# A change to a kernel

A Trainium2 kernel in raw Bass. Each change is traced through the code before it is run; then its result is given, and at the end why.

## The inputs

The reference program's inputs, by name, type and shape:

~~~text
x: float32 [2500, 256]
src: int32 [80000]
dst: int32 [80000]
L0_gnn_W_l: float32 [256, 256]
L0_gnn_W_r: float32 [256, 256]
L0_gnn_b_r: float32 [256]
L0_mix_Wq: float32 [256, 256]
L0_mix_bq: float32 [256]
L0_mix_Wk: float32 [256, 256]
L0_mix_bk: float32 [256]
L0_mix_Wv: float32 [256, 256]
L0_mix_bv: float32 [256]
L0_mix_Wo: float32 [256, 256]
L0_mix_bo: float32 [256]
L0_mix_W1: float32 [256, 1024]
L0_mix_b1: float32 [1024]
L0_mix_W2: float32 [1024, 256]
L0_mix_b2: float32 [256]
L0_mix_ln1_g: float32 [256]
L0_mix_ln1_b: float32 [256]
L0_mix_ln2_g: float32 [256]
L0_mix_ln2_b: float32 [256]
L0_ffn_attention_mask: float32 [8, 1, 1, 512]
L0_ffn_wr: float32 [256, 1]
L0_ffn_br: float32 [1]
L0_ffn_w1: float32 [256, 1024]
L0_ffn_b1: float32 [1024]
L0_ffn_w2: float32 [1024, 256]
L0_ffn_b2: float32 [256]
~~~

## The kernel

This version passes the check below. Parts that the changes do not touch are left out, as marked.

~~~python
import concourse.bass as bass
from concourse import mybir
from contextlib import ExitStack
P = 128
N = 2500
D = 256
DK = D // P
H = 1024
HK = H // P
HEADS = 8
DH = D // HEADS
HPC = P // DH
E = 80000
NT = -(-N // P)
LAST = N - (NT - 1) * P
# ... lines 16 to 18 left out
NW = NT * WPB
WG = 5
GW = NW // WG
TPW = 2
RUN = TPW * P
ER = 64
KEYS = W * NT
WPU = 4
UPB = WPB // WPU
TPU = WPU * TPW
TPH = TPU // 2
OH = 4
EP = 125
EK = E // ER // EP
EPS = 1e-5
# ... lines 34 to 40 stand in the diff
    def __init__(self, n, j=None):
        self.n, self.j, self.par = n, j, n % 2
        self.i = n if j is None else j * 2 + n
        self.half = n // 2 if j is None else j + n // 2
    def back(self, k):
        return Tile(self.n - k, self.j)
    def real(self):
        return self.j is not None or 0 <= self.n < NT
    def done(self, per=1):
        if self.j is None:
# ... lines 51 to 60 left out
def wait(eng, sem, value):
    if not isinstance(value, int) or value > 0:
        eng.wait_ge(sem, value)
# ... lines 64 to 68 left out
class Chain:
    def __init__(self, eng, sem, per, tile=0):
        self.eng, self.sem, self.per, self.base, self.n = eng, sem, per, tile * per, 0
    def __call__(self, ins, met=None):
        self.n += 1
        assert self.n <= self.per
        ins.then_inc(self.sem, 1)
        if met:
            wait_apart(self.eng, self.sem, self.base + self.n, met)
        else:
            self.eng.wait_ge(self.sem, self.base + self.n)
def gps_layer(nc, x, src, dst, w_l, w_r, w_q, w_k, w_v, w_o, w_1, w_2, f_1, f_2, rows, cols, out,
              xq_d, xg_d, w_d, xb_d):
    f32, f16, i32 = mybir.dt.float32, mybir.dt.float16, mybir.dt.int32
    ALU, ACT = mybir.AluOpType, mybir.ActivationFunctionType
    V, G, A, T = nc.vector, nc.gpsimd, nc.scalar, nc.tensor
    NR = len(ROWS)
    ctx = ExitStack()
    with ctx:
        def sb(name, shape, dt=f32):
            return ctx.enter_context(nc.sbuf_tensor(name, shape, dt))
        def over(held, at, shape, dt=f32):
            size, n = {f32: 4, i32: 4, f16: 2}[dt], 1
            for k in shape[1:]:
                n *= k
            end = at + -(-n * size // 4)
            v = held[0:shape[0], at:end].bitcast(dt)[:, 0:n] if dt != f32 else held[0:shape[0], at:end]
            if len(shape) == 3:
                v = v.rearrange("p (a b) -> p a b", a=shape[1])
            if len(shape) == 4:
                v = v.rearrange("p (a b c) -> p a b c", a=shape[1], b=shape[2])
            return v, end
# ... lines 101 to 107 left out
        e_m = sb("e", [P, (DK + 2 * HK) * 2 * P])
# ... lines 109 to 117 left out
        ident = sb("ident", [P, P])
        same_head = sb("same_head", [P, P])
        head_of = sb("head_of", [P, HPC])
        later = sb("later", [P, P])
        iota = sb("iota", [P, P, TPH], f16)
        one16 = sb("one16", [P, 1], f16)
# ... lines 124 to 133 left out
        dlast, at = over(adj_m, 0, [EP, EK, ER], i32)
        e_d, at = over(adj_m, at, [GW, WG, RUN], i32)
        passed, at = over(e_m, 0, [EP, EK, NW], f16)
        e_a, at = over(e_m, 0, [GW, WG, RUN], i32)
        e_b, at = over(e_m, at, [GW, WG, RUN], i32)
        e_c, at = over(e_m, at, [GW, WG, RUN], i32)
# ... lines 140 to 145 left out
        scol = sb("scol", [P, NW * TPW], f16)
        kcol = sb("kcol", [P, NW * TPW], f16)
        blk = sb("blk", [P, 2, 2, WPB * TPW], f16)
        oh_m = sb("oh", [P, OH * (P + KEYS) * TPU // 2])
        oh_s, at = over(oh_m, 0, [P, OH, 2, P * TPH], f16)
        oh_k, at = over(oh_m, at, [P, OH, 2, KEYS * TPH], f16)
        oh_s, oh_k = (oh.rearrange("p u h (n j) -> p u h n j", j=TPH) for oh in (oh_s, oh_k))
        oh_e, _ = over(oh_m, 0, [P, P], f16)
# ... lines 154 to 156 left out
        msg = sb("msg", [P, 2 * D], f16)
# ... lines 158 to 162 left out
        xs, at = over(hid_m, 0, [P, 2, D])
        lo32, at = over(hid_m, at, [P, D])
        xt_s, at = over(hid_m, at, [P, 2, D])
        qp_s, at = over(hid_m, at, [P, 2, D])
        kb, at = over(oh_m, 0, [P, D])
        kmin, at = over(oh_m, at, [P, D])
        kexp, at = over(oh_m, at, [P, D])
        qb, at = over(oh_m, at, [P, D])
        qmin, at = over(oh_m, at, [P, D])
        qexp, at = over(oh_m, at, [P, D])
        kphi, at = over(oh_m, at, [P, 2, D])
        vv, at = over(oh_m, at, [P, 2, DK, P + 1])
        io_m = sb("io", [P, 6 * D])
        wkv, at = over(io_m, 0, [P, DK, 2 * D])
        wq, at = over(io_m, at, [P, DK, D])
        ksum = sb("ksum", [P, DK])
        kvm = sb("kvm", [P, DK, CW])
        qs, at = over(io_m, 0, [P, 2, D])
        xts, at = over(io_m, at, [P, 2, D])
        xin, at = over(io_m, at, [P, 2, D])
# ... lines 183 to 193 left out
        ht, at = over(hid_m, 0, [P, HK, P])
# ... lines 195 to 201 left out
        ves = sb("ves", [P, 3])
        rs = sb("rs", [P, 3])
        cgb = sb("cgb", [P, D])
# ... lines 205 to 213 stand in the diff
        oh_b, at = over(adj_m, at, [P, NT, 2 * NS], f16)
        tok_b, at = over(adj_m, at, [P, NT, 2 * 2 * NS], f16)
# ... lines 216 to 223 stand in the diff
        stok = sb("stok", [P, 2, 2 * NS])
        sidf = sb("sidf", [P, 2 * NS])
        sid = sb("sid", [P, 2 * NS], i32)
        gx2, _ = over(acc_m, 0, [P, 2 * NS, 2 * D])
        x2t, at = over(e_m, 0, [P, DK, 2 * P])
        gt, at = over(e_m, at, [P, 2, HK * 2 * P])
# ... lines 230 to 236 stand in the diff
        pS, pK = (bank[0], bank[1], bank[4]), (bank[2], bank[3], bank[5])
        pF, pR = bank[0:2] + bank[5:7], (bank[7], bank[2])
        names = """const rows_in cols_in wkv_in wq_in w_in dst_in pad vset eset epass cnt idx gat
            var rstd ln xs_ready xn_ready x16 x16c xT xTc KV kvb kc kmin kexp kphi Q qb qmin qexp
            qphi acc kvm cov flag etr ecol tot blkc oh win Aev agg num att atc aggr aggn T1 T1c OG
            og ogc ve1 r1 x1c x1p x1 gxb T2 T2c W1 rel W2 y1 ln2c ve2 r2 z1 x2c x2 ve3 r3 ln3c
            xn2 wsum w base wt wtc wd wrow beats beaten rank sids sidc wsc ybj ranked picked T3 T3c F1 gel F2 yoc yo f_in rint ohb scop
# ... lines 244 to 255 left out
        CH = NT // 4
        x_t = x[0:(NT - 1) * P, :].rearrange("(c p) f -> p c f", p=P)
        dst_r = dst.rearrange("(t e) -> t e", e=ER)
# ... lines 259 to 265 stand in the diff
            part = cols_[:, b * 2 * GW * TPW:(b * 2 + n) * GW * TPW]
            return (part.rearrange("p (g w j) -> p g j w", g=n, j=TPW),
                    banks[b][:, 0:n * GW * TPW].rearrange("p (g j w) -> p g j w", g=n, j=TPW))
        block = ctx.enter_context(nc.Block())
        @block.sync
        def _(sp):
# ... lines 272 to 276 left out
            sp.dma_start(xn[0:LAST, NT - 1, :], x[N - LAST:N, :]).then_inc(s_x[3], 16)
            weights = {2: (wo, w_o), 3: (wl, w_l), 4: (wrr, w_r), NT - 1: (w1, w_1), NT: (w2, w_2),
                       NT + 1: (f1, f_1), NT + 2: (f2, f_2)}
            def store(st):
# ... lines 281 to 288 left out
                if st.j is None and st.n in weights:
# ... lines 290 to 298 left out
            with sp.If(fast == 0):
                sp.wait_ge(s["x16"], NT)
                sp.dma_start(xg_d.rearrange("(c p) f -> p c f", p=P), xn16[:, :, :]).then_inc(s["sx"], 16)
                with sp.Fori(0, ET) as e:
# ... lines 303 to 309 stand in the diff
                        wait(sp, s["num"], t.back(2).done())
                        sp.dma_start(qs[:, t.par, :], xq_d[t.i, :, D:2 * D]).then_inc(s_q[t.par], 16)
                if st.j is None and st.n == 0:
                    q_of(st)
                q_of(t)
                if st.real():
                    if st.back(2).real():
                        wait_apart(sp, s["OG"], st.back(2).done(), (s["flag"], 1))
                        wait_apart(sp, s["og"], st.back(2).done(), (s["flag"], 1))
                    sp.dma_start(xts[:, st.par, :], xq_d[st.i, :, 0:D]).then_inc(s_xt[st.par], 16)
                    if st.j is None and st.n == NT - 1:
                        sp.dma_start(xin[0:LAST, st.par, :], x[N - LAST:N, :]).then_inc(s_xi[st.par], 16)
# ... lines 322 to 324 left out
                if t3.real():
# ... lines 326 to 328 left out
                    if t3.j is None and t3.n == NT - 1:
                        sp.dma_start(out[N - LAST:N, :], pair[1][0:LAST, :]).then_inc(s_os[t3.par], 16)
# ... lines 331 to 341 stand in the diff
                sp.wait_ge(s_sc[u], 16 * NS)
        @block.gpsimd
        def _(pool):
            link = Chain(pool, s["const"], NCONST)
# ... lines 346 to 349 left out
            G.memset(one16[:, :], 1.0).then_inc(s["eset"], 1)
            link(G.memset(minus_half[:, :], -0.5))
            link(G.memset(ident[:, :], 0.0))
            link(G.affine_select(out=ident[:, :], in_=ident[:, :], compare_op=ALU.not_equal, fill=1.0, base=0,
                                 pattern=[[-1, P]], channel_multiplier=1))
            for u in range(2):
                link(G.memset(vv[:, u, :, P:P + 1], 1.0))
# ... lines 357 to 365 left out
            link(G.memset(ones[:, :], 1.0))
            link(G.memset(scale_lo[:, :], LO))
            link(G.iota(iota[:, :, :], pattern=[[1, P], [0, TPH]], base=0, channel_multiplier=0,
                        allow_small_or_imprecise_dtypes=True))
            link(G.memset(same_head[:, :], 0.0))
            link(G.memset(head_of[:, :], 0.0))
            link(G.memset(later[:, :], 1.0))
            link(G.affine_select(out=later[:, :], in_=later[:, :], compare_op=ALU.is_gt, fill=0.0, base=0,
                                 pattern=[[1, P]], channel_multiplier=-1))
            link(G.iota(tok[:, :, 0], pattern=[[0, NT]], base=0, channel_multiplier=1,
                        allow_small_or_imprecise_dtypes=True))
            link(G.iota(tok[:, :, 1], pattern=[[1, NT]], base=0, channel_multiplier=0,
# ... lines 378 to 385 stand in the diff
                r = slice(h * DH, (h + 1) * DH)
                link(G.memset(same_head[r, r], 1.0))
                link(G.memset(head_of[r, h:h + 1], 1.0))
            link(G.memset(acc[:, :, :], 0.0))
            link(G.memset(dacc[:, :], 0.0))
            pool.wait_ge(s["rows_in"], 16)
            link(G.tensor_tensor(cgb[:, :], row["bg"], row["c2"], ALU.add))
            assert link.n == link.per
            with pool.Fori(0, NT) as t:
                c16 = Chain(pool, s["x16c"], 2, t)
                wait_apart(pool, s["xn_ready"], t + 1, (s["var"], 1))
                xt = xn[:, bass.ds(t, 1), :].rearrange("p a f -> p (a f)")
                hi = xn16[:, bass.ds(t, 1), 0:D].rearrange("p a f -> p (a f)")
                lo = xn16[:, bass.ds(t, 1), D:2 * D].rearrange("p a f -> p (a f)")
                c16(G.tensor_copy(hi, xt), met=(s["var"], 1))
                c16(G.tensor_tensor(lo32[:, :], xt, hi, ALU.subtract), met=(s["var"], 1))
                G.tensor_tensor(lo, lo32[:, :], scale_lo[:, :].broadcast_to([P, D]), ALU.mult).then_inc(s["x16"], 1)
# ... lines 403 to 410 left out
            def norm_tail(st):
# ... lines 412 to 417 left out
                if t1.real():
                    pool.wait_ge(s["ve1"], t1.done())
                    G.tensor_tensor(rs[:, 0:1], ves[:, 0:1], minus_half[:, 0:1], ALU.pow).then_inc(s["r1"], 1)
                    pool.wait_ge(s["og"], t1.done())
# ... lines 422 to 424 left out
                    G.tensor_tensor(x1a[:, :], x1a[:, :], row["g1"], ALU.mult).then_inc(s["x1p"], 1)
# ... lines 426 to 429 left out
                if t2.real():
# ... lines 431 to 433 left out
                    G.tensor_tensor(z1[:, :], z1[:, :], row["g2"], ALU.mult).then_inc(s["x2c"], 1)
# ... lines 435 to 438 left out
            pool.wait_ge(s["const"], NCONST)
# ... lines 440 to 455 left out
        def _(act):
# ... lines 457 to 460 left out
            act.dma_start(rowt[:, :], rows.partition_broadcast(P)).then_inc(s["rows_in"], 16)
            act.wait_ge(s["cols_in"], 16)
            def qkv(st):
                t = st.back(1)
                if t.real():
                    act.wait_ge(s["xT"], t.done())
                    wait(act, s["Q"], t.back(2).done())
                    if t.j is not None or t.n >= 2:
                        act.wait_ge(s_st[t.par], t.half * 16)
                    A.activation(xt_s[:, t.par, :], pT[t.par][:, 0:D], ACT.Copy).then_inc(s["xTc"], 1)
                t = st.back(2)
                if t.real():
                    act.wait_ge(s["Q"], t.done())
                    wait(act, s["qphi"], t.back(1).done())
                    for m in range(DK):
                        i = A.activation(qb[:, m * P:(m + 1) * P], pQ[t.par][:, m * P:(m + 1) * P], ACT.Identity,
# ... lines 477 to 480 left out
                    A.activation(kexp[:, :], kmin[:, :], ACT.Exp).then_inc(s["kexp"], 1)
                    act.wait_ge(s["qmin"], t.done())
                    A.activation(qexp[:, :], qmin[:, :], ACT.Exp).then_inc(s["qexp"], 1)
            steps(act, NT + 2, qkv)
            for b in range(3):
# ... lines 486 to 491 stand in the diff
                    wait(act, s["num"], a.back(2).done())
                A.activation(adj[:, a.par, :, w * WPU * W:(w + 1) * WPU * W],
                             pW[w % 2][:, 0:WPU * KEYS].rearrange("p (d c) -> p c d", c=NT), ACT.Copy).then_inc(s["Aev"], 1)
            def mix(st):
                a, t1, t2 = st, st.back(1), st.back(2)
                if t2.real():
# ... lines 498 to 503 stand in the diff
                def relu(half):
                    act.wait_ge(s["W1"], t2.i * 2 + half + 1)
                    for m in range(half * HK // 2, (half + 1) * HK // 2):
                        i = A.activation(ht[:, m, :], pH[half][:, (m % 4) * P:(m % 4 + 1) * P], ACT.Relu,
# ... lines 508 to 512 left out
                if t1.real():
                    act.wait_ge(s["T1"], t1.done())
                    wait(act, s["OG"], t1.back(1).done())
                    A.activation(at_t[:, :, :].rearrange("p k q -> p (k q)"), pX[:, :], ACT.Copy).then_inc(s["T1c"], 1)
                if t2.real():
                    relu(1)
                if a.real():
                    adj_out(a, 2)
                if a.real():
# ... lines 522 to 533 stand in the diff
                for m in range(HK):
                    if m % 2 == 0:
                        act.wait_ge(s["F1"], q * HK // 2 + m // 2 + 1)
                    if m == 0:
                        wait(act, s["F2"], (q - 1) * 2)
                    i = A.activation(gt[:, q % 2, m, :], pF[m // 2][:, m % 2 * 2 * P:(m % 2 + 1) * 2 * P],
# ... lines 540 to 543 left out
        def _(dve):
            link = Chain(dve, s["vset"], 40)
            V.memset(xn[LAST // 32 * 32:P, NT - 1, :], 0.0).then_inc(s["pad"], 1)
            dve.wait_ge(s["dst_in"], 16)
            link(V.tensor_copy(dlastf[:, :], dlast[:, :, ER - 1]))
# ... lines 549 to 552 left out
            for q in range(4):
# ... lines 554 to 556 left out
                if q in (0, 3):
                    lot = slice(0, CH) if q == 0 else slice(CH, NT)
                    link(i)
                    for c in range(lot.start, lot.stop):
                        i = V.bn_aggr(mv[:, c, :], stats[:, c, :])
                    link(i)
                    V.tensor_scalar(ve[:, lot], mv[:, lot, 1], EPS, None, ALU.add).then_inc(s["var"], 1)
# ... lines 564 to 569 left out
            def sources():
                dve.wait_ge(s["gat"], 16 * 2 * WG)
                link(V.tensor_scalar(e_c[:, :, :], e_a[:, :, :], 7, None, ALU.logical_shift_right))
                link(V.tensor_scalar(e_d[:, :, :], e_a[:, :, :], P - 1, None, ALU.bitwise_and))
            def edge_keys():
                link(V.tensor_copy(e_f[0], e_d[:, :, :]))
                for g in range(WG):
                    i = V.tensor_scalar(e_f[3][:, g, :], e_b[:, g, :], float(NT), key0[:, g:g + 1], ALU.mult, ALU.add)
                link(i)
            def count_found():
                link(V.tensor_tensor(e_f[3], e_f[3], e_c[:, :, :], ALU.add))
                link(V.tensor_scalar(e_f[1], e_f[3], 0.0, None, ALU.is_ge))
                V.scalar_tensor_tensor(out=e_f[2].rearrange("p a b -> p (a b)"),
                                       in0=e_f[3].rearrange("p a b -> p (a b)"), scalar=float(KEYS),
                                       in1=e_f[1].rearrange("p a b -> p (a b)"),
                                       op0=ALU.is_lt, op1=ALU.mult, accum_out=cov[:, :]).then_inc(s["cov"], 1)
            edge_work = {0: sources, 1: edge_keys, NT - 1: count_found}
            def qkv(st):
                if st.real():
# ... lines 589 to 593 left out
                    V.tensor_scalar(xs[:, t.par, :], xt, m, r, ALU.subtract, ALU.mult).then_inc(s["xs_ready"], 1)
                    V.tensor_scalar(xt, xt, m, r, ALU.subtract, ALU.mult).then_inc(s["xn_ready"], 1)
                    if t.j is None and t.n == 0:
# ... lines 597 to 628 left out
            dve.wait_ge(s["const"], NCONST)
# ... lines 630 to 648 left out
            with dve.If(fast == 0):
                V.memset(dcol[:, :], 0.0).then_inc(s["sacc"], 1)
                dve.wait_ge(s["sacc"], 1)
                with dve.Fori(0, ET) as e:
                    dve.wait_ge(s["sdst"], (e + 1) * 16)
                    V.tensor_copy(dcol[:, :], didx[:, :]).then_inc(s["sc"], 1)
                    with dve.Fori(0, NT) as b:
# ... lines 656 to 665 left out
                        V.tensor_tensor(db, pN[:, 0:1], db, ALU.add).then_inc(s["sc"], 1)
# ... lines 667 to 683 left out
            def heads_and_mean(t):
# ... lines 685 to 694 left out
                V.tensor_tensor(at_in[:, 2:4, :].rearrange("p k (h f) -> p k h f", h=HPC),
                                state[:, :, 0:P].rearrange("p k (h f) -> p k h f", h=HPC),
                                den[:, 1, :].rearrange("p (k h) -> p k h", k=DK).unsqueeze(3).broadcast_to(
                                    [P, DK, HPC, DH]), ALU.mult).then_inc(s["att"], 1)
                dve.wait_ge(s["agg"], t.done())
                lk(V.tensor_tensor(agg1[:, :], pG[:, 0:D], acc[:, bass.ds(t.i, 1), :].rearrange("p a f -> p (a f)"),
                                   ALU.add))
                V.scalar_tensor_tensor(out=agg1[:, :], in0=pG[:, D:2 * D], scalar=1 / LO, in1=agg1[:, :],
                                       op0=ALU.mult, op1=ALU.add).then_inc(s["aggr"], 1)
                dve.wait_ge(s["aggr"], t.done())
                lk(V.tensor_scalar(at_in[:, 0:2, :].rearrange("p k f -> p (k f)"), agg1[:, :], deg[:, 2:3], None,
                                   ALU.mult))
# ... lines 707 to 710 left out
            def after_attention(t):
                lk = Chain(dve, s["ogc"], 4, t.i)
                dve.wait_ge(s["OG"], t.done())
                V.tensor_tensor(r1[:, :], pN[:, 0:D], row["bo"], ALU.add).then_inc(s["ogc"], 1)
                dve.wait_ge(s_xi[t.par], (t.half + 1) * 16)
                wait(dve, s["gxb"], t.back(1).done())
                V.tensor_tensor(gx[:, :], pN[:, D:2 * D], xin[:, t.par, :], ALU.add).then_inc(s["og"], 1)
# ... lines 718 to 721 left out
            def norm1(t):
                dve.wait_ge(s["r1"], t.done())
                wait(dve, s["x1"], t.back(1).done())
                V.tensor_scalar(x1a[:, :], r1[:, :], mvs[:, 0, 0:1], rs[:, 0:1], ALU.subtract, ALU.mult).then_inc(s["x1c"], 1)
            def after_ff(t):
                lk = Chain(dve, s["ln2c"], 3, t.i)
# ... lines 728 to 735 left out
            def norm2(t):
                dve.wait_ge(s["r2"], t.done())
                wait(dve, s["x2"], t.back(1).done())
                V.tensor_scalar(z1[:, :], r2[:, :], mvs[:, 1, 0:1], rs[:, 1:2], ALU.subtract, ALU.mult).then_inc(s["z1"], 1)
            def stats3(t):
                lk = Chain(dve, s["ln3c"], 2, t.i)
                dve.wait_ge(s["x2"], t.done())
                statistics(lk, 2, x2[:, :], s["ve3"])
            def norm3(t):
                dve.wait_ge(s["r3"], t.done())
                wait(dve, s["base"], t.back(2).done())
                if t.j is not None or t.n >= 2:
                    dve.wait_ge(s_bs[t.par], t.half * 16)
                    dve.wait_ge(s_os[t.par], t.half * 16)
                V.tensor_scalar(xb[:, t.par, 0:D], x2[:, :], mvs[:, 2, 0:1], rs[:, 2:3], ALU.subtract, ALU.mult).then_inc(s["xn2"], 1)
                dve.wait_ge(s["xn2"], t.done())
                V.tensor_tensor_reduce(out=yb[:, :], in0=xb[:, t.par, 0:D], in1=row["wr"], scale=1.0, scalar=0.0,
# ... lines 753 to 760 stand in the diff
                    one_hots(a, 3)
                if t3.real():
                    stats3(t3)
# ... lines 764 to 767 left out
                if a.real():
                    for w in range(5, UPB):
                        one_hots(a, w)
# ... lines 771 to 776 stand in the diff
                if b.real():
                    one_hots(b, 0)
                if t2.real():
                    norm2(t2)
# ... lines 781 to 818 stand in the diff
            V.tensor_scalar(ranki[:, 1, :], ranki[:, 0, :], P - 1, None, ALU.bitwise_and)
            ri(V.tensor_scalar(ranki[:, 2, :], ranki[:, 0, :], 7, None, ALU.logical_shift_right))
            ri(V.tensor_copy(rankh[:, :, :], ranki[:, 1:3, :]))
# ... lines 822 to 826 left out
            V.tensor_tensor(tok_b[:, :, :, :], oh_b[:, :, :].unsqueeze(2).broadcast_to([P, NT, 2, 2 * NS]),
                            tok[:, :, :].unsqueeze(3).broadcast_to([P, NT, 2, 2 * NS]), ALU.mult).then_inc(s["ohb"], 1)
            dve.wait_ge(s["picked"], 1)
            sl = Chain(dve, s["sidc"], 2)
            sl(V.tensor_copy(stok[:, :, :].rearrange("p a b -> p (a b)"), pY[:, 0:4 * NS]))
            sl(V.scalar_tensor_tensor(out=sidf[:, :], in0=stok[:, 1, :], scalar=float(P), in1=stok[:, 0, :],
                                      op0=ALU.mult, op1=ALU.add))
            V.tensor_scalar(sid[:, :], sidf[:, :], float(N - 1), None, ALU.min).then_inc(s["sids"], 1)
            for q in range(NS):
                wk = Chain(dve, s["wsc"], 1, q)
                dve.wait_ge(s_gx[q], 32)
                wait(dve, s["yo"], 2 * q)
                for u in range(2):
                    if u:
                        dve.wait_ge(s["ybj"], 2 * q + 1)
                    i = V.tensor_tensor_reduce(out=yb[:, :], in0=gx2[:, 2 * q + u, 0:D], in1=row["wr"], scale=1.0,
                                               scalar=0.0, op0=ALU.mult, op1=ALU.add, accum_out=ws[:, 0, u:u + 1])
# ... lines 844 to 846 left out
                for u in range(2):
# ... lines 848 to 852 left out
                    V.scalar_tensor_tensor(out=yo[:, u, :], in0=yo[:, u, :], scalar=ws[:, 1, u:u + 1],
                                           in1=gx2[:, c, D:2 * D], op0=ALU.mult, op1=ALU.add).then_inc(s["yo"], 1)
        @block.tensor
        def _(pe):
            pe.wait_ge(s["epass"], 1)
            for g in range(WG):
                for k in range(EK):
                    i = T.matmul(pT[0][0:GW, g:g + 1], passed[:, k, g * GW:(g + 1) * GW], one16[0:EP, :],
# ... lines 861 to 866 left out
            def transpose_edges(b):
                for g in range(2 * b, min(2 * b + 2, WG)):
                    for j in range(TPW):
                        for bk, e in ((pS[b], e_a), (pK[b], e_d)):
                            col = (g % 2 * TPW + j) * GW
                            i = T.transpose(bk[:, col:col + GW], e[:, g, j * P:(j + 1) * P].bitcast(f32),
                                            ident[0:GW, 0:GW])
                i.then_inc(s["etr"], 1)
            def edges_found():
                pe.wait_ge(s["cov"], 1)
                pe.wait_ge(s["const"], NCONST)
                pe.wait_ge(s["qb"], NT)
                pe.wait_ge(s["kvb"], NT)
                T.matmul(pQ[0][:, 0:1], ones[0:GW, :], cov[:, :], start=True, stop=True).then_inc(s["tot"], 1)
                transpose_edges(0)
                transpose_edges(1)
            def qkv(st):
                if st.j is None and st.n == NT + 2:
                    edges_found()
                t = st.back(1)
                if t.real():
                    pe.wait_ge(s["xs_ready"], t.done())
                    wait(pe, s["xTc"], t.back(2).done())
                    for k in range(DK):
                        i = T.transpose(pT[t.par][:, k * P:(k + 1) * P], xs[:, t.par, k * P:(k + 1) * P], ident[:, :])
                    i.then_inc(s["xT"], 1)
                t = st.back(2)
                if t.real():
                    pe.wait_ge(s["xTc"], t.done())
                    wait(pe, s["kvb"], t.back(2).done())
                    for k in range(DK):
                        i = T.matmul(pKV[t.par][:, :], xt_s[:, t.par, k * P:(k + 1) * P], wkv[:, k, :],
# ... lines 899 to 901 left out
                    for m in range(DK):
                        for k in range(DK):
                            i = T.matmul(pQ[t.par][:, m * P:(m + 1) * P], wq[:, k, m * P:(m + 1) * P],
# ... lines 905 to 907 left out
                if t.real():
                    r = LAST if t.j is None and t.n == NT - 1 else P
                    pe.wait_ge(s["kphi"], t.done())
                    for k in range(DK):
                        i = T.matmul(pAcc[k][:, 0:P + 1], kphi[0:r, t.par, k * P:(k + 1) * P], vv[0:r, t.par, k, :],
                                     start=(t.j is None and t.n == 0), stop=(t.j is None and t.n == NT - 1))
# ... lines 914 to 921 left out
            with pe.If(fast == 0):
                with pe.Fori(0, ET) as e:
                    wait_apart(pe, s["sg"], (e + 1) * 16, (s["flag"], 1))
                    with pe.Fori(0, NT) as b:
                        pe.wait_ge(s["soh"], e * NT + b + 1)
                        T.matmul(pG[:, :], oh_e[:, :], msg[:, :], start=True, stop=True)
                        T.matmul(pN[:, 0:1], oh_e[:, :], one16[:, :], start=True, stop=True).then_inc(s["smm"], 1)
# ... lines 929 to 931 left out
            def window(a, w):
                pe.wait_ge(s["oh"], a.i * UPB + w + 1)
                if w >= 2 or a.j is not None or a.n > 0:
                    pe.wait_ge(s["Aev"], a.i * UPB + w - 1)
                for v in range(WPU):
                    for j in range(TPW):
                        h, e = divmod(v * TPW + j, TPH)
# ... lines 939 to 944 stand in the diff
                        i = T.matmul(pH[m // 4][:, (m % 4) * P:(m % 4 + 1) * P], w_sb[:, k, m * P:(m + 1) * P],
                                     xt[:, k, :], start=(k == 0), stop=(k == DK - 1))
                    if m % 4 == 3:
                        i.then_inc(out_sem, 1)
            def from_hidden(w_sb, h, in_sem, t, out_sem):
                for m in range(HK):
                    pe.wait_ge(in_sem, t.i * 2 + m // 4 + 1)
                    i = T.matmul(pY[:, 0:D], h[:, m, :], w_sb[:, m, :], start=(m == 0), stop=(m == HK - 1))
                i.then_inc(out_sem, 1)
            def mix(st):
                a, t1, t2 = st, st.back(1), st.back(2)
                if t2.real():
                    pe.wait_ge(s["x1"], t2.done())
                    wait(pe, s["T1c"], t2.done())
                    for k in range(DK):
                        i = T.transpose(pX[:, k * P:(k + 1) * P], x1[:, t2.par, k * P:(k + 1) * P], ident[:, :])
# ... lines 961 to 963 left out
                    window(a, 1)
                if t2.real():
# ... lines 966 to 971 stand in the diff
                    wait(pe, s["T2c"], t1.back(1).done())
                    for k in range(4):
                        i = T.transpose(pX[:, k * P:(k + 1) * P], at_in[:, k, :], ident[:, :])
# ... lines 975 to 978 left out
                if t1.real():
                    pe.wait_ge(s_xt[t1.par], (t1.half + 1) * 16)
                    for k in range(DK):
                        T.matmul(pN[:, D:2 * D], xts[:, t1.par, k * P:(k + 1) * P], wrr[:, k, :], start=(k == 0),
                                 stop=False)
                    pe.wait_ge(s["T1c"], t1.done())
                    for k in range(DK):
                        T.matmul(pN[:, D:2 * D], at_t[:, k, :], wl[:, k, :], start=False, stop=(k == DK - 1))
                    for k in range(DK):
                        i = T.matmul(pN[:, 0:D], at_t[:, 2 + k, :], wo[:, k, :], start=(k == 0), stop=(k == DK - 1))
# ... lines 989 to 995 left out
                if a.real():
                    window(a, 6)
                    window(a, 7)
                    wait(pe, s["og"], a.back(1).done())
                    pe.wait_ge(s_q[a.par], (a.half + 1) * 16)
                    for k in range(DK):
# ... lines 1002 to 1007 stand in the diff
                    i.then_inc(s["agg"], 1)
                    for c in range(NT):
                        i = T.matmul(pN[:, DK * CW:DK * CW + 1], adj[:, a.par, c, :], one16[:, :], start=(c == 0),
# ... lines 1011 to 1028 stand in the diff
                r = min(P, N - c * P)
# ... lines 1030 to 1036 stand in the diff
            pe.wait_ge(s["aggr"], NT)
            pe.wait_ge(s["f_in"], 16 * 2)
            def second_layer(q):
                for u in range(2):
                    wait(pe, s["yoc"], 2 * (q - 1) + u + 1)
                    for m in range(HK):
                        if u == 0 and m % 2 == 0:
                            pe.wait_ge(s["gel"], q * HK // 2 + m // 2 + 1)
                        i = T.matmul(pR[u][:, 0:D], gt[:, q % 2, m, u * P:(u + 1) * P], f2[:, m, :],
                                     start=(m == 0), stop=(m == HK - 1))
                    i.then_inc(s["F2"], 1)
            for q in range(NS):
                pe.wait_ge(s_gx[q], 32)
                wait(pe, s["T3c"], q)
                for k in range(DK):
                    for u in range(2):
                        i = T.transpose(pX[:, (k * 2 + u) * P:(k * 2 + u + 1) * P],
                                        gx2[:, 2 * q + u, k * P:(k + 1) * P], ident[:, :])
# ... lines 1055 to 1058 left out
                for m in range(HK):
                    if m % 2 == 0:
                        wait(pe, s["gel"], (q - 1) * HK // 2 + m // 2 + 1)
                    for k in range(DK):
                        i = T.matmul(pF[m // 2][:, m % 2 * 2 * P:(m % 2 + 1) * 2 * P], f1[:, k, m * P:(m + 1) * P],
# ... lines 1064 to 1067 left out
def kernel(**inputs):
# ... lines 1069 to 1077 left out
    cols = [m["bq"].reshape(-1, P).T, m["b1"].reshape(-1, P).T, f["b1"].reshape(-1, P).T]
    given = [
        ("x", a["x"]), ("src", a["src"]), ("dst", a["dst"]), ("w_l", g["W_l"].T), ("w_r", g["W_r"].T),
# ... lines 1081 to 1089 left out
    args.append(nc.dram_tensor("out_0", (N, D), mybir.dt.float32, kind="ExternalOutput").ap())
    args.append(nc.dram_tensor("xq_d", (NT, P, 2 * D), mybir.dt.float32, kind="Internal").ap())
    args.append(nc.dram_tensor("xg_d", (NT * P, 2 * D), mybir.dt.float16, kind="Internal").ap())
    args.append(nc.dram_tensor("w_d", (NT * P,), mybir.dt.float32, kind="Internal").ap())
# ... lines 1094 to 1097 left out
~~~

## The check

Each version is built for the chip and then run in the instruction-level simulator with its race detector on. The run must end, and the outputs must be finite and agree with the reference within bounds. A version can fail by a data race, a semaphore race, a deadlock, NaN or inf, wrong values, a read of memory that it has not written, or a refusal by the build. The simulator fills memory that was never written with NaN and refuses most reads of bytes that still belong to an earlier tile.

## Change 1, to the kernel above

~~~diff
--- before.py
+++ after.py
@@ -34,7 +34,9 @@
 LO = 2.0 ** 11
 KEEP = int(0.5 * N) - 1
 NS = -(-KEEP // (2 * P))
-BY_ACT = 12
+ET1 = 16
+EN = ET1 * P
+BY_ACT = 10
 ROWS = ["bk", "bv", "bo", "g1", "c1", "b2", "g2", "c2", "bg", "wr", "fb2"]
 CW = P + HPC
 class Tile:
@@ -205,9 +207,10 @@
         wraw = sb("wraw", [P, 1])
         wall = sb("wall", [P, NT])
         xn16_m = xn16[:, :, :].rearrange("p c f -> p (c f)").bitcast(f32)
-        wrow, at = over(xn16_m, 0, [P, N])
-        beats, at = over(xn16_m, at, [P, 2, NT * P], f16)
-        scrap, _ = over(e_m, 0, [P, 2, N], f16)
+        wrow, at = over(e_m, 0, [P, N])
+        beats1, at = over(e_m, at, [P, 2, EN], f16)
+        beats2, at = over(xn16_m, 0, [P, 4, NT * P - EN], f16)
+        scrap, _ = over(oh_m, 0, [P, 2, EN], f16)
         tok = sb("tok", [P, NT, 2], f16)
         oh_r, at = over(adj_m, 0, [P, NT // TPH, P * TPH], f16)
         oh_r = oh_r.rearrange("p g (n j) -> p g n j", j=TPH)
@@ -216,8 +219,7 @@
         tok_b = tok_b.rearrange("p c (a b) -> p c a b", a=2)
         ranki = sb("ranki", [P, 3, NT], i32)
         rankh, at = over(adj_m, at, [P, 2, NT], f16)
-        ahead = sb("ahead", [P, NT])
-        ahead2 = sb("ahead2", [P, NT])
+        ahead = sb("ahead", [P, 4, NT])
         n_later = sb("n_later", [P, NT])
         rank = sb("rank", [P, NT])
         iota_b = sb("iota_b", [P, 2 * NS], f16)
@@ -230,7 +232,8 @@
         gt = gt.rearrange("p u (m t) -> p u m t", m=HK)
         yo, at = over(hid_m, 0, [P, 2, D])
         ws = sb("ws", [P, 2, 2])
-        wt = sb("wt", [NT, P])
+        wt1 = sb("wt1", [ET1, P])
+        wt2 = sb("wt2", [NT - ET1, P])
         bank = [ctx.enter_context(nc.psum_tensor(f"bank{i}", [P, 512], f32)) for i in range(8)]
         pT, pKV, pQ, pAcc = bank[0:2], bank[2:4], bank[4:6], bank[6:8]
         pW, pG, pX, pN, pH, pY = bank[0:2], bank[2], bank[3], bank[4], bank[5:7], bank[7]
@@ -259,7 +262,7 @@
         src_r = src.rearrange("(t e) -> t e", e=ER)
         src_c = src.rearrange("(n a) -> n a", a=1)
         dst_c = dst.rearrange("(n a) -> n a", a=1)
-        NCONST = 29
+        NCONST = 28
         VSET = 15
         def edge_columns(cols_, banks, b):
             n = min(2, WG - 2 * b)
@@ -303,7 +306,16 @@
                     wait_apart(sp, s["sacc"], e + 1, (s["flag"], 1))
                     sp.dma_start(sidx[:, :], src_c[bass.ds(e * P, P), :]).then_inc(s["ssrc"], 16)
                     sp.dma_start(didx[:, :], dst_c[bass.ds(e * P, P), :]).then_inc(s["sdst"], 16)
+            def weights_row(lot):
+                lo, hi, w_t = ((0, EN, wt1), (EN, NT * P, wt2))[lot]
+                sp.wait_ge(s["wtc"], lot + 1)
+                sp.dma_start(w_d[lo:hi].rearrange("(c p) -> c p", p=P), w_t[:, :]).then_inc(s["wd"], 16)
+                sp.wait_ge(s["wd"], 16 * (lot + 1))
+                hi = min(hi, N)
+                sp.dma_start(wrow[:, lo:hi], w_d[lo:hi].partition_broadcast(P)).then_inc(s["wrow"], 16)
             def load_store(st):
+                if st.j is None and st.n == NT:
+                    weights_row(0)
                 t = st.back(-1)
                 def q_of(t):
                     if t.real():
@@ -331,11 +343,7 @@
                     else:
                         sp.dma_start(out[bass.ds(t3.i * P, P), :], pair[1]).then_inc(s_os[t3.par], 16)
             steps(sp, NT + 3, load_store)
-            sp.wait_ge(s["wtc"], 1)
-            sp.dma_start(w_d.rearrange("(c p) -> c p", p=P), wt[:, :]).then_inc(s["wd"], 16)
-            sp.wait_ge(s["wd"], 16)
-            sp.wait_ge(s["agg"], NT)
-            sp.dma_start(wrow, w_d[0:N].partition_broadcast(P)).then_inc(s["wrow"], 16)
+            weights_row(1)
             for u in range(2):
                 sp.wait_ge(s_bs[u], 16 * NT // 2)
                 sp.wait_ge(s_os[u], 16 * NT // 2)
@@ -378,8 +386,7 @@
                         allow_small_or_imprecise_dtypes=True))
             link(G.iota(n_later[:, :], pattern=[[-P, NT]], base=N - 1, channel_multiplier=-1,
                         allow_small_or_imprecise_dtypes=True))
-            link(G.memset(ahead[:, :], 0.0))
-            link(G.memset(ahead2[:, :], 0.0))
+            link(G.memset(ahead[:, :, :], 0.0))
             link(G.iota(iota_b[:, :], pattern=[[1, 2 * NS]], base=0, channel_multiplier=0,
                         allow_small_or_imprecise_dtypes=True))
             for h in range(HPC):
@@ -486,6 +493,13 @@
                 act.wait_ge(s["etr"], b + 1)
                 out_, in_ = edge_columns(scol, pS, b)
                 A.activation(out_, in_, ACT.Copy).then_inc(s["scop"], 1)
+            def sum_beats(lot, c):
+                n = lot * ET1 + c
+                act.wait_ge(s["beats"], n + 1)
+                wait(act, s["beaten"], n - 1)
+                held = beats1[:, c % 2, c * P:EN] if lot == 0 else beats2[:, c % 4, 0:N - EN]
+                width = EN - c * P if lot == 0 else N - EN
+                A.activation(scrap[:, n % 2, 0:width], held, ACT.Copy, accum_out=ahead[:, lot, c:c + 1]).then_inc(s["beaten"], 1)
             def adj_out(a, w):
                 act.wait_ge(s["win"], a.i * UPB + w + 1)
                 if w == 0:
@@ -498,6 +512,8 @@
                     act.wait_ge(s["T2"], t2.done())
                     wait(act, s["W1"], t2.back(1).done(2))
                     A.activation(x1t[:, :, :].rearrange("p k q -> p (k q)"), pX[:, 0:D], ACT.Copy).then_inc(s["T2c"], 1)
+                if st.j is None and st.n == NT + 1:
+                    sum_beats(0, 0)
                 if a.real():
                     adj_out(a, 0)
                     adj_out(a, 1)
@@ -522,12 +538,10 @@
                     for w in range(3, UPB):
                         adj_out(a, w)
             steps(act, NT + 2, mix)
+            for c in range(1, ET1):
+                sum_beats(0, c)
             for c in range(BY_ACT):
-                r = min(P, N - c * P)
-                act.wait_ge(s["beats"], c + 1)
-                wait(act, s["beaten"], c - 1)
-                A.activation(scrap[0:r, c % 2, 0:N - c * P],
-                             beats[0:r, c % 2, c * P:N], ACT.Copy, accum_out=ahead[0:r, c:c + 1]).then_inc(s["beaten"], 1)
+                sum_beats(1, c)
             for q in range(NS):
                 act.wait_ge(s["T3"], q + 1)
                 A.activation(x2t[:, :, :].rearrange("p k q -> p (k q)"), pX[:, :], ACT.Copy).then_inc(s["T3c"], 1)
@@ -753,8 +767,41 @@
                                        op0=ALU.mult, op1=ALU.add, accum_out=wraw[:, :]).then_inc(s["wsum"], 1)
                 dve.wait_ge(s["wsum"], t.done())
                 V.tensor_tensor(wall[:, bass.ds(t.i, 1)], wraw[:, :], br, ALU.add).then_inc(s["w"], 1)
+            def compare(c):
+                lo, hi = c * P, c * P + P
+                if c == 0:
+                    dve.wait_ge(s["wrow"], 16)
+                wait(dve, s["beaten"], c - 1)
+                wait(dve, s["ranked"], c - 1)
+                me = wall[:, c:c + 1]
+                i = V.scalar_tensor_tensor(out=beats1[:, c % 2, lo:hi], in0=wrow[:, lo:hi], scalar=me,
+                                           in1=later[:, :], op0=ALU.is_le, op1=ALU.mult)
+                if hi < EN:
+                    i = V.tensor_scalar(beats1[:, c % 2, hi:EN], wrow[:, hi:EN], me, None, ALU.is_le)
+                i.then_inc(s["beats"], 1)
+            def compare_last(c):
+                r = min(P, N - c * P)
+                wait(dve, s["beaten"], min(ET1 + c - 3, ET1 + BY_ACT))
+                wait(dve, s["ranked"], ET1 + c - 3)
+                me = wall[0:r, c:c + 1]
+                lo = max(c * P, EN)
+                if c >= ET1:
+                    i = V.scalar_tensor_tensor(out=beats2[0:r, c % 4, lo - EN:lo - EN + r], in0=wrow[0:r, lo:lo + r],
+                                               scalar=me, in1=later[0:r, 0:r], op0=ALU.is_le, op1=ALU.mult,
+                                               accum_out=ahead[0:r, 2, c:c + 1])
+                    lo += r
+                if c < BY_ACT:
+                    i = V.tensor_scalar(beats2[:, c % 4, lo - EN:N - EN], wrow[:, lo:N], me, None, ALU.is_le)
+                elif lo < N:
+                    i = V.tensor_scalar(beats2[:, c % 4, lo - EN:N - EN], wrow[:, lo:N], me, None, ALU.is_le, ALU.add,
+                                        accum_out=ahead[:, 1, c:c + 1])
+                i.then_inc(s["beats"], 1)
             def mix(st):
                 a, t1, t2, t3 = st, st.back(1), st.back(2), st.back(3)
+                step = st.n if st.j is None else None
+                if step == NT:
+                    dve.wait_ge(s["wt"], 1)
+                    V.tensor_copy(wt1[:, :], bank[1][0:ET1, 0:P]).then_inc(s["wtc"], 1)
                 if t1.real():
                     heads_and_mean(t1)
                 if a.real():
@@ -771,6 +818,11 @@
                 if t1.real():
                     after_attention(t1)
                     norm1(t1)
+                if step == NT:
+                    compare(0)
+                    compare(1)
+                if step == NT + 1:
+                    compare(3)
                 if t2.real():
                     after_ff(t2)
                 b = st.back(-1)
@@ -781,38 +833,31 @@
                 if b.real():
                     one_hots(b, 1)
                     one_hots(b, 2)
+                if step == NT:
+                    compare(2)
+                if step == NT + 1:
+                    compare(4)
             dve.wait_ge(s["scop"], 3)
             first_block = Tile(0)
             for w in range(3):
                 one_hots(first_block, w)
             steps(dve, NT + 3, mix)
-            dve.wait_ge(s["wt"], 1)
-            V.tensor_copy(wt[:, :], pX[0:NT, 0:P]).then_inc(s["wtc"], 1)
-            dve.wait_ge(s["agg"], NT)
-            V.memset(beats[:, :, N:NT * P], 0.0)
-            dve.wait_ge(s["wrow"], 16)
+            dve.wait_ge(s["wt"], 2)
+            V.tensor_copy(wt2[:, :], bank[1][0:NT - ET1, P:2 * P]).then_inc(s["wtc"], 1)
+            for c in range(5, ET1):
+                compare(c)
+            V.memset(beats2[:, :, N - EN:NT * P - EN], 0.0)
+            dve.wait_ge(s["wrow"], 32)
             for c in range(NT):
-                r = min(P, N - c * P)
-                lo, hi = c * P, c * P + r
-                wait(dve, s["beaten"], min(c - 1, BY_ACT))
-                wait(dve, s["ranked"], c - 1)
-                me = wall[0:r, c:c + 1]
-                add = {} if c < BY_ACT else {"accum_out": ahead[0:r, c:c + 1]}
-                i = V.scalar_tensor_tensor(out=beats[0:r, c % 2, lo:hi], in0=wrow[0:r, lo:hi], scalar=me,
-                                           in1=later[0:r, 0:r], op0=ALU.is_le, op1=ALU.mult, **add)
-                if hi < N and c < BY_ACT:
-                    i = V.tensor_scalar(beats[0:r, c % 2, hi:N], wrow[0:r, hi:N], me, None, ALU.is_le)
-                elif hi < N:
-                    i = V.tensor_scalar(beats[0:r, c % 2, hi:N], wrow[0:r, hi:N], me, None, ALU.is_le, ALU.add,
-                                        accum_out=ahead2[0:r, c:c + 1])
-                i.then_inc(s["beats"], 1)
-            rl = Chain(dve, s["rank"], 3)
-            dve.wait_ge(s["beaten"], BY_ACT)
-            dve.wait_ge(s["beats"], NT)
-            rl(V.tensor_tensor(ahead[:, :], ahead[:, :], ahead2[:, :], ALU.add))
-            rl(V.tensor_tensor(rank[:, :], n_later[:, :], ahead[:, :], ALU.subtract))
-            dve.wait_ge(s["ranked"], NT)
-            rl(V.tensor_tensor(rank[:, :], rank[:, :], pN[:, 0:NT], ALU.add))
+                compare_last(c)
+            rl = Chain(dve, s["rank"], 4)
+            dve.wait_ge(s["beaten"], ET1 + BY_ACT)
+            dve.wait_ge(s["beats"], ET1 + NT)
+            rl(V.tensor_tensor(ahead[:, 3, :], ahead[:, 0, :], ahead[:, 1, :], ALU.add))
+            rl(V.tensor_tensor(ahead[:, 3, :], ahead[:, 3, :], ahead[:, 2, :], ALU.add))
+            rl(V.tensor_tensor(rank[:, :], n_later[:, :], ahead[:, 3, :], ALU.subtract))
+            dve.wait_ge(s["ranked"], ET1 + NT)
+            rl(V.tensor_tensor(rank[:, :], rank[:, :], bank[0][:, 0:NT], ALU.add))
             dve.wait_ge(s["num"], NT)
             ri = Chain(dve, s["rint"], 4)
             ri(V.tensor_scalar(ranki[:, 0, :], rank[:, :], 0.0, None, ALU.max))
@@ -939,6 +984,14 @@
                         i = T.matmul(pW[w % 2][:, v * KEYS:(v + 1) * KEYS], oh_s[:, w % OH, h, :, e],
                                      oh_k[:, w % OH, h, :, e], start=(j == 0), stop=(j == TPW - 1))
                 i.then_inc(s["win"], 1)
+            def add_beats(lot, c):
+                r = min(P, N - c * P)
+                pe.wait_ge(s["beats"], lot * ET1 + c + 1)
+                for b in range(max(c, ET1 * lot), (ET1, NT)[lot]):
+                    lhs = beats2[0:r, c % 4, (b - ET1) * P:(b - ET1 + 1) * P] if lot else beats1[:, c % 2, b * P:(b + 1) * P]
+                    i = T.matmul(bank[0][:, b:b + 1], lhs, one16[0:r, :], start=(lot == 0 and c == 0 and b == 0),
+                                 stop=(lot == 1 and c == NT - 1))
+                i.then_inc(s["ranked"], 1)
             def to_hidden(w_sb, xt, out_sem):
                 for m in range(HK):
                     for k in range(DK):
@@ -966,6 +1019,9 @@
                     pe.wait_ge(s["T2c"], t2.done())
                     wait(pe, s["rel"], t2.back(1).done(2))
                     to_hidden(w1, x1t, s["W1"])
+                if st.j is None and st.n == NT + 1:
+                    add_beats(0, 0)
+                    add_beats(0, 1)
                 if t1.real():
                     pe.wait_ge(s["att"], t1.done())
                     pe.wait_ge(s["atc"], t1.done(5))
@@ -1002,6 +1058,9 @@
                         T.matmul(pN[:, k * CW:(k + 1) * CW], qs[:, a.par, k * P:(k + 1) * P], kvm[:, k, :],
                                  start=True, stop=True)
                     pe.wait_ge(s["Aev"], a.i * UPB + UPB)
+                    if a.j is None and a.n == NT - 1:
+                        pe.wait_ge(s["w"], ET1)
+                        T.transpose(bank[1][0:ET1, 0:P], wall[:, 0:ET1], ident[:, :]).then_inc(s["wt"], 1)
                     wait(pe, s["aggr"], a.back(1).done())
                     for c in range(NT):
                         i = T.matmul(pG[:, :], adj[:, a.par, c, :], xn16[:, c, :], start=(c == 0), stop=(c == NT - 1))
@@ -1011,18 +1070,13 @@
                                      stop=(c == NT - 1))
                     i.then_inc(s["num"], 1)
             steps(pe, NT + 2, mix)
+            for c in range(2, ET1):
+                add_beats(0, c)
             pe.wait_ge(s["w"], NT)
-            pe.wait_ge(s["T1c"], NT)
-            pe.wait_ge(s["T2c"], NT)
-            T.transpose(pX[0:NT, 0:P], wall[:, :], ident[:, :]).then_inc(s["wt"], 1)
-            pe.wait_ge(s["og"], NT)
+            pe.wait_ge(s["wtc"], 1)
+            T.transpose(bank[1][0:NT - ET1, P:2 * P], wall[:, ET1:NT], ident[:, :]).then_inc(s["wt"], 1)
             for c in range(NT):
-                r = min(P, N - c * P)
-                pe.wait_ge(s["beats"], c + 1)
-                for b in range(c, NT):
-                    i = T.matmul(pN[:, b:b + 1], beats[0:r, c % 2, b * P:(b + 1) * P], one16[0:r, :],
-                                 start=(c == 0 and b == 0), stop=(c == NT - 1))
-                i.then_inc(s["ranked"], 1)
+                add_beats(1, c)
             pe.wait_ge(s["y1"], NT)
             pe.wait_ge(s["ohb"], 1)
             for c in range(NT):
@@ -1030,7 +1084,10 @@
                 i = T.matmul(pY[:, 0:4 * NS], oh_r[0:r, c // TPH, :, c % TPH],
                              tok_b[0:r, c, :, :].rearrange("p a b -> p (a b)"), start=(c == 0), stop=(c == NT - 1))
             i.then_inc(s["picked"], 1)
-            pe.wait_ge(s["wtc"], 1)
+            pe.wait_ge(s["wtc"], 2)
+            pe.wait_ge(s["rank"], 4)
+            pe.wait_ge(s["T1c"], NT)
+            pe.wait_ge(s["T2c"], NT)
             pe.wait_ge(s["sidc"], 1)
             pe.wait_ge(s["Aev"], NT * UPB)
             pe.wait_ge(s["rel"], NT * 2)
~~~

### Trace

1. The hunks in order.
 - Constants: ET1=16, EN=2048, BY_ACT 12 to 10.
 - Buffers: `wrow` and new `beats1` go into `e_m`, `beats2` into `xn16_m`, `scrap` into `oh_m`. `ahead` becomes [P,4,NT], `ahead2` goes, `wt` splits into `wt1` and `wt2`.
 - NCONST 29 to 28; one memset removed.
 - sync: `weights_row(lot)`, lot 0 at step NT, lot 1 after the steps; uses wtc, wd, wrow.
 - ACT: `sum_beats`, (0,0) inside step NT+1, the rest after the steps; uses beats, beaten.
 - DVE: `compare`, `compare_last`, a `wt1` copy at step NT, compares 0 to 4 inside steps NT and NT+1, a new tail, rank chain of 4.
 - PE: `add_beats` into bank[0], first transpose into bank[1] at a.n == NT-1, second after the steps, new waits before the T3 loop.

2. Sizes. N=2500 and P=128 give NT=20, LAST=68, KEEP=1249, NS=5. The windows run w=0..7, so UPB=8 and WPB=32; KEYS=80 follows if W=P/WPB=4. `e_m` holds (2+16)*256=4608 words; `wrow` takes 2500 and `beats1` 2*2048 halves = 2048 words, ending at 4548. `beats2` is 4*512 halves = 1024 words inside the 5120 of `xn16`. `scrap` is 2048 words inside 4*208*4=3328. All fit. Growth is `ahead` by 160 bytes and `wt` by 512, under 1 KiB, so no sum is needed. Two memsets become one, so 29 becomes 28 and the assertion `link.n == link.per` is kept.

3. Do the new overlays collide with live data? `e_m` held `e_a`, last read in the printed lines by edge transposes on PE long before step NT; the `wrow` DMA waits for wtc 1, which follows PE's wt 1. `scrap` covers `oh_s`; ACT reaches step NT+1 only after `adj_out` of block 19 met win=160, so PE has read the one-hots. `beats2` is written after `wt >= 2`, and PE's agg matmuls over `xn16` come earlier in its queue; the Trainium skill states that matmuls complete in program order. These close.

4. Is the first transpose fed? PE at a.n=19 waits `s["w"], ET1`, that is tiles 0..15. With `t3 = st.back(3)` tile 15 belongs to DVE step 18. The exact `norm3` call is in left-out lines, but no printed part of DVE step 18 needs PE's step 19. The preceding `pe.wait_ge(s["Aev"], a.i * UPB + UPB)` is 160, so ACT has finished with bank[1]. The write goes to bank[1][0:16,0:128]; DVE copies it at step 20 after wt 1 and raises wtc to 1.

5. Does sync at step 20 block anyone? It waits wtc 1, writes `w_d[0:2048]`, waits wd 16, broadcasts to `wrow[:,0:2048]`, wrow=16. DVE waits for wrow 16 only in `compare(0)`, later in the same step than the copy that gives wtc 1. No cycle there.

6. Compares inside the steps. DVE step 20: `compare(0)`, `compare(1)` (c-1 ≤ 0, no beaten or ranked wait), beats=2, then `after_ff(18)`, `norm2(18)`, `compare(2)` waiting beaten ≥ 1 and ranked ≥ 1. Those come from ACT step 21 `sum_beats(0, 0)` and PE step 21 `add_beats(0, 0)`. ACT step 21 first needs T2 of tile 19, which needs x1 of tile 19, fed by `norm1(t1)` in DVE step 20, ahead of `compare(0)`. PE step 21 needs the same x1, T2c, and rel of tile 18. So beaten=1, ranked=2 arrive and `compare(2)` runs: beats=3.

7. DVE step 21: `compare(3)` waits beaten ≥ 2 and ranked ≥ 2. Ranked is 2 already. Beaten 2 is `sum_beats(0, 1)`, after ACT's steps; ACT needs W1 for its relus of tile 19, issued by PE before `add_beats`. Beats=4. `compare(4)` waits beaten ≥ 3, ranked ≥ 3: `sum_beats(0, 2)` and PE's tail `add_beats(0, 2)` both need beats ≥ 3, which holds. Beats=5. The in-step part therefore moves.

8. Now the tails, PE against DVE. PE after its steps: `for c in range(2, ET1): add_beats(0, c)`, then `pe.wait_ge(s["w"], NT)`, `pe.wait_ge(s["wtc"], 1)`, then the second transpose with `.then_inc(s["wt"], 1)`. Inside, `pe.wait_ge(s["beats"], lot * ET1 + c + 1)`: c=2 needs 3, c=3 needs 4, c=4 needs 5, c=5 needs 6, c=15 needs 16.

9. DVE after its steps, in order: `dve.wait_ge(s["wt"], 2)`, the `wt2` copy, then `for c in range(5, ET1): compare(c)`. Beats stands at 5 when DVE meets the wait: calls 0, 1, 2 at step NT and 3, 4 at step NT+1 are the only earlier ones, and `compare_last` comes later still.

10. Can wt reach 2 otherwise? The diff holds both increments of wt: PE's transpose at a.n == NT-1 and the one after the lot 0 loop. PE passes c=4 with beats 5, giving ranked=5, and stops at c=5 waiting for beats ≥ 6. The sixth increment is `compare(5)`, behind DVE's wait for wt ≥ 2. The second increment of wt is behind PE's c=5. Each queue runs its own waits in order, so PE waits on DVE and DVE on PE for ever. ACT is stuck too: `sum_beats(0, 5)` needs beats 6; sync sits in `weights_row(1)` on wtc 2.

11. Remaining places. bank[0] gets one start at c=0,b=0, whose clear covers the whole bank by the Trainium skill's PSUM page; other columns then overwrite once and accumulate. The second transpose waits wtc 1 against DVE's read of bank[1]. Before F1 reuses banks 0 and 1, the added waits `wtc` 2 and `rank` 4 stand. `beats2` has four slots and waits ET1+c-3 on ranked. Columns 452..511 are zeroed by the memset. wd and wrow second increments follow the first waits through wtc 2. None of these fails sooner.

12. Forecast: no race, unwritten read or refusal is found in the printed lines ahead of the tails, while the crossed waits on wt 2 and beats 6 hold on every schedule. The kernel is expected to stop with PE at `add_beats(0, 5)` and DVE at `wait_ge(s["wt"], 2)`: a deadlock.

Verdict before the run: it deadlocks (chance of passing: 3 in 100).

### Result

The version deadlocked.

~~~text
DeadlockException: Deadlock detected!
simulate(): machine quiescent with 41 timeline(s) still parked — deadlock:
  core 0 I-1306: parked on SemWait { wait: SyncWait { sync_type: semaphore, id: 185, ant_name: Some("s_beats"), wait_mode: sem_ge_imm, wait_value: Some(6), wait_reg: None }, receive_overhead_ns: 4 }
  core 0 I-2777: parked on SemWait { wait: SyncWait { sync_type: semaphore, id: 181, ant_name: Some("s_wt"), wait_mode: sem_ge_imm, wait_value: Some(2), wait_reg: None }, receive_overhead_ns: 7 }
  core 0 I-350: parked on SemWait { wait: SyncWait { sync_type: semaphore, id: 182, ant_name: Some("s_wtc"), wait_mode: sem_ge_imm, wait_value: Some(2), wait_reg: None }, receive_overhead_ns: 0 }
  core 0 I-4878: parked on SemWait { wait: SyncWait { sync_type: semaphore, id: 185, ant_name: Some("s_beats"), wait_mode: sem_ge_imm, wait_value: Some(6), wait_reg: None }, receive_overhead_ns: 29 }
[cut]
~~~

## Trying a fix

Step 10 of the trace already found this fault. I-1306 and I-4878 are parked on `s_beats` at 6, I-2777 is parked on `s_wt` at 2, and I-350 is parked on `s_wtc` at 2, the wait of `weights_row(1)`. The rest of the message is cut. The repair must issue `compare(5)` to `compare(15)` before the wait for the second `wt`.

~~~diff
--- before.py
+++ after.py
@@ -843,8 +843,8 @@
                 one_hots(first_block, w)
             steps(dve, NT + 3, mix)
+            for c in range(5, ET1):
+                compare(c)
             dve.wait_ge(s["wt"], 2)
             V.tensor_copy(wt2[:, :], bank[1][0:NT - ET1, P:2 * P]).then_inc(s["wtc"], 1)
-            for c in range(5, ET1):
-                compare(c)
             V.memset(beats2[:, :, N - EN:NT * P - EN], 0.0)
             dve.wait_ge(s["wrow"], 32)
~~~

The eleven compares raise `beats` to 16 and need only `beaten` and `ranked` up to 14, so PE can finish lot 0 and raise `wt` to 2. They read `wall` columns 5 to 15, already covered by `wt` 1. The memset of `beats2` stays behind `wt` 2, hence behind the reads of `xn16`. No count or space changes. What remains is a fault in the unreached tail or one resting on left-out lines, which seems unlikely. Chance of passing: 87 in 100.

The patched version passed the check.

The run confirms that the stop is gone and that nothing behind it fails in the simulator; the patched version was not run on a chip. The patch cures the fault. It keeps PE's order, in which the second `wt` already comes after every comparison of lot 0, so the DMAs of `weights_row(1)` cannot run beside `compare(5)` to `compare(15)`. "The repair must issue" is too strong: PE's second transpose, with its two waits, could instead stand between `add_beats(0, 4)` and `add_beats(0, 5)`.

## Why change 1 failed

The rule comes from the code: each queue meets its waits in order, so a wait must not stand ahead of an instruction that the other queue needs before it can signal that wait. In the kernel before the change, the only transpose of `wall` came before PE's loop over `beats`, so it needed no comparison.

A chip would hang too (not run): the waits are semaphore instructions in the program, and the Trainium skill's page on debugging hangs names unsatisfiable semaphore waits as a cause.

The trace in hindsight. The forecast was right, and by the real cause. Steps 8 to 10 decided it, and they hold. Step 2 rested on an assumed `W=P/WPB=4`, and step 4 on the left-out `norm3` call; the stop at `beats` 6 shows that the first transpose was fed, which settles step 4's doubt. Step 11 named no second fault; the patched version, with the same remaining lines, settles step 3's overlay questions and step 11's bank questions for the simulator only.

To carry over. When part of a loop of handshakes moves ahead into earlier steps on one engine, count how far the producer gets before its next foreign wait, and check that the consumer's loop does not need one more before it signals that wait.
